# Two-layer graph attention over 4096 nodes with typed edges

A Trainium2 kernel in raw Bass, and a series of changes to it. Each change is traced through the code, then its result is given.

The kernel runs as hand-synchronized blocks for preparation, layer 0, the step between the layers, layer 1 and the final projection. In layer 0, four target blocks of 1024 columns are walked in eight units of 512 source rows, each unit split into two halves. The vector engine clips the raw codes into a two-slot `code` buffer and builds the masked weights `t0`. The tensor engine transposes codes into `tp` and accumulates numerators and denominators in `u_ps`, while the scalar engine copies the transposed codes out, stores them and squares the codes to decide which program the later layers run. Counting semaphores with initial credits (`squared`, `transposed`, `t_ready`, `multiplied`, `codes_stored`) and plain counts (`code_ready`, `codes_out`) order the reuse of the slots.

## The inputs

The reference program's inputs, by name, type and shape:

~~~text
x: float32 [4096, 64]
adj: int32 [4096, 4096]
L0_gnn_W: float32 [64, 64]
L0_gnn_a: float32 [128, 1]
L1_gnn_Qw: float32 [64, 512]
L1_gnn_Qb: float32 [512]
L1_gnn_Kw: float32 [64, 512]
L1_gnn_Kb: float32 [512]
L1_gnn_Vw: float32 [64, 512]
L1_gnn_Vb: float32 [512]
L1_gnn_a: float32 [8, 1024, 8]
L1_gnn_Pw: float32 [512, 64]
L1_gnn_Pb: float32 [64]
~~~

## The kernel

This version passes the check below. Parts that the changes do not touch are left out, as marked.

~~~python
from contextlib import ExitStack
import concourse.bass as bass
from concourse import mybir
F32 = mybir.dt.float32
BF16 = mybir.dt.bfloat16
I8 = mybir.dt.int8
I32 = mybir.dt.int32
ALU = mybir.AluOpType
ACT = mybir.ActivationFunctionType
AX = mybir.AxisListType
P = 128
N = 4096
F = 64
NT = N // P
H = 8
TYPES = 8
KINDS = TYPES + 1
KH = KINDS * H
D1 = F * H
DC = D1 // P
SLOPE0 = 0.01
SLOPE1 = 0.2
EPS = 1e-5
LIMIT = 80.0
IB0 = 1024
IT0 = IB0 // P
UNIT = 512
UNITS = N // UNIT
HALF_J = 2
HALVES = 2 * UNITS
NB0 = N // IB0
RAW = 4
CAPPED = (1, 0)
CAP = 2.0 ** 120
BANK = 512
IB1 = 2048
NB1 = N // IB1
HG = 4
GROUPS = H // HG
VISITS = NB1 * GROUPS
PAIRS = HG // 2
UNROLL = 4
STEPS = NT // UNROLL
class Shared:
    pass
def gat_program(nc, x, xT, adj, w0, w0T, a12, qwT, qb, kwT, kb, vwT, vb, a_cat, pw, pb, out):
    ctx = ExitStack()
    g = Shared()
    g.ctx = ctx
    g.x, g.xT, g.adj, g.w0, g.w0T, g.a12, g.out = x, xT, adj, w0, w0T, a12, out
    g.qwT, g.qb, g.kwT, g.kb, g.vwT, g.vb, g.a_cat, g.pw, g.pb = qwT, qb, kwT, kb, vwT, vb, a_cat, pw, pb
    def dram(name, shape, dt):
        return nc.dram_tensor(name, shape, dt).ap()
    g.codes_dram = dram("codes_t", (N, N), I8)
    g.r0_dram = dram("r0_row", (NT, P), F32)
    g.r_dram = dram("r_rows", (KH, N), F32)
    g.c_dram = dram("c_rows", (KH, N), F32)
    g.acc_dram = dram("acc_t", (VISITS * KINDS, P, PAIRS, IB1), F32)
    with ctx:
        def sb(name, shape, dt, stack=ctx):
            return stack.enter_context(nc.sbuf_tensor(name, shape, dt))
        def sem(name):
            return ctx.enter_context(nc.semaphore(name))
        g.sb, g.sem = sb, sem
        g.ident = sb("ident", [P, P], F32)
        g.ident_b = sb("ident_b", [P, P], BF16)
        g.ones = sb("ones", [P, P], F32)
        g.neg_kind = sb("neg_kind", [P, KINDS], F32)
        g.minus_half = sb("minus_half", [P, 1], F32)
        g.g_fold = sb("g_fold", [P, 2 * KH], F32)
        g.vp_fold = sb("vp_fold", [P, H // 2, 2 * F + 2], F32)
        g.out_bias = sb("out_bias", [P, F], F32)
        g.general = sb("general", [1, 1], I32)
        g.x_sb = sb("x_sb", [P, NT, F], F32)
        g.u_all = sb("u0_all", [P, 2, N], F32)
        g.w0_twice = sb("w0_twice", [P, F], F32)
        g.den_rows = sb("den_rows", [P, 1], F32)
        g.hsum = sb("hsum", [P, F], F32)
        g.off_sum = sb("off_sum", [P, NB0 * UNITS], F32)
        with ExitStack() as first:
            g.tau0 = sb("tau0", [P, NT], F32, first)
            g.x0_w = sb("x0_w", [P, NT, F], F32, first)
            g.w0_rep = sb("w0_rep", [P, NT, 32], F32, first)
            g.r0_bc = sb("r0_bc", [P, N], F32, first)
            g.raw = sb("raw", [P, RAW, IT0, UNIT], I32, first)
            g.raw_loaded = [sem(f"raw_loaded{n}") for n in range(RAW)]
            prepare(nc, g)
            layer0(nc, g)
        g.x1 = sb("x1", [P, NT, F], F32)
        g.x1_one = sb("x1_one", [P, NT * F], F32)
        g.tau = sb("tau", [P, NT * KH], F32)
        g.w_exp = sb("w_exp", [P, NT * KH], F32)
        between(nc, g)
        layer1(nc, g)
        final(nc, g)
class Chain:
    def __init__(self, eng, semaphore):
        self.eng, self.semaphore, self.count = eng, semaphore, 0
    def __call__(self, instruction):
        self.count += 1
        instruction.then_inc(self.semaphore, 1)
        self.eng.wait_ge(self.semaphore, self.count)
def over_rows(ap, shape):
    return ap.unsqueeze(1).to_broadcast(shape)
def over_columns(ap, shape):
    return ap.unsqueeze(2).to_broadcast(shape)
def load_adj(sp, g, b, u):
    rows = g.adj[bass.ds(b * IB0, IB0), u * UNIT:(u + 1) * UNIT]
    sp.dma_start(g.raw[:, u % RAW, :, :], rows.rearrange("(t p) j -> p t j", p=P)).then_inc(g.raw_loaded[u % RAW], 16)
def either(eng, g, program):
    flag = eng.value_load(g.general[0:1, 0:1], min_val=0, max_val=1)
    with eng.If(flag != 0):
        program(KINDS)
    with eng.Else():
        program(2)
def prepare(nc, g):
# ... lines 117 to 127 left out
    NP = H // 2
    with ExitStack() as local:
# ... lines 130 to 151 left out
        ps = [local.enter_context(nc.psum_tensor(f"prep_ps{i}", [P, BANK], F32)) for i in range(8)]
# ... lines 153 to 166 left out
        def _(sp):
            for dst, src in first_inputs:
                sp.dma_start(dst, src).then_inc(loaded, 16)
            for u in range(RAW):
                load_adj(sp, g, 0, u)
            sp.wait_ge(r_copied, 1)
            sp.dma_start(g.r0_dram, r0T[:]).then_inc(r_stored, 16)
            sp.wait_ge(r_stored, 16)
            row = g.r0_dram.rearrange("t p -> (t p)").unsqueeze(0)
            sp.dma_start(r0_bc[:], row.to_broadcast([P, N])).then_inc(r_bcast, 16)
            sp.wait_ge(r_bcast, 16)
        @block.gpsimd
        def _(pool):
            pool.memset(g.ident[:], 0.0).then_inc(consts, 1)
            pool.memset(g.ident_b[:], 0.0).then_inc(consts, 1)
            pool.wait_ge(consts, 2)
            for m in (g.ident, g.ident_b):
                pool.affine_select(out=m[:], in_=m[:], compare_op=ALU.not_equal, fill=1.0, base=0,
                                   pattern=[[-1, P]], channel_multiplier=1).then_inc(consts, 1)
            pool.memset(g.ones[:], 1.0).then_inc(consts, 1)
            pool.memset(g.minus_half[:], -0.5).then_inc(consts, 1)
            for k in range(KINDS):
                code = k if k < TYPES else -1
                pool.memset(g.neg_kind[:, k:k + 1], float(-code)).then_inc(consts, 1)
        CONSTS = 6 + KINDS
        @block.scalar
        def _(act):
            with nc.allow_non_contiguous_dma(reason="biases of one column"):
                for dst, src in weights:
                    act.dma_start(dst, src).then_inc(w_loaded, 16)
            act.wait_ge(expo_ready, 1)
            nc.scalar.activation(r0[:], expo[:, 0, :], ACT.Exp).then_inc(exps_done, 1)
            nc.scalar.activation(tau0[:], expo[:, 1, :], ACT.Exp).then_inc(exps_done, 1)
            nc.scalar.activation(w_0[:], expo[:, 2, :], ACT.Exp).then_inc(exps_done, 1)
        @block.vector
        def _(dve):
# ... lines 203 to 232 left out
            for s in range(2):
                cols = slice(s * F, (s + 1) * F - 1)
                nc.vector.tensor_tensor(qk_d[:, :, cols], qk_m[:, :, 0:F - 1],
                                        qk_m[:, :, F - 1:F].to_broadcast([P, 2 * DC, F - 1]),
# ... lines 237 to 248 left out
            for s in range(2):
                rows = slice(s * F, (s + 1) * F)
                step(nc.vector.tensor_copy(g.vp_fold[rows, :, s * F:(s + 1) * F],
                                           ps[3][rows, 0:NP * F].rearrange("p (q c) -> p q c", q=NP)))
                step(nc.vector.tensor_copy(
                    g.vp_fold[rows, :, 2 * F + s:2 * F + s + 1],
                    over_rows(g.ident[rows, (s + 1) * F - 1:(s + 1) * F], [F, NP, 1])))
            step(nc.vector.tensor_copy(g.out_bias[:], ps[4][:, 0:F]))
        @block.tensor
        def _(pe):
# ... lines 259 to 277 left out
            nc.tensor.matmul(ps[7][:, 0:F], xsum[:], g.w0_twice[0:F, :], start=True, stop=True).then_inc(pe_hsum, 1)
            pe.wait_ge(w_loaded, 16 * len(weights))
            pe.wait_ge(fold_in, H + 5)
            for s in range(2):
                for d in range(DC):
                    nc.tensor.matmul(ps[2][:, s * TYPES * H:(s + 1) * TYPES * H], qk_d[:, s * DC + d, :],
                                     a_sb[:, s * DC + d, :], start=(d == 0), stop=(d == DC - 1))
            for h in range(H):
                rows = slice((h % 2) * F, (h % 2 + 1) * F)
                nc.tensor.matmul(ps[3][rows, (h // 2) * F:(h // 2 + 1) * F], vwT_d[:, h, :], pw_sb[:, h, :],
                                 start=True, stop=True)
            nc.tensor.matmul(ps[4][:, 0:F], g.ones[0:1, :], pb_sb[:], start=True, stop=False)
            for h in range(H):
                last = nc.tensor.matmul(ps[4][:, 0:F], vb_bc[:, h, :], pw_sb[:, h, :], start=False,
                                        stop=(h == H - 1))
            last.then_inc(pe_fold, 1)
def layer0(nc, g):
    sem = g.sem
    code_ready = sem("code_ready")
    squared = sem("squared")
    transposed = sem("transposed")
    dense_ready = sem("dense_ready")
    t_ready = sem("t0_ready")
    multiplied = sem("multiplied")
    codes_out = sem("codes_out")
    codes_stored = [sem(f"codes_stored{n}") for n in range(2)]
    cap_ready = sem("cap_ready")
    u_copied = sem("u_copied")
    CREDIT = 4
    T_CREDIT = 2 * HALF_J
    DENSE = 2 * HALF_J - sum(CAPPED)
    with ExitStack() as local:
        code = g.sb("code", [P, 2, IT0, UNIT], BF16, local)
        junk = g.sb("junk", [P, IT0 * UNIT], BF16, local)
        dense = g.sb("dense", [P, HALF_J, IB0], F32, local)
        t0 = g.sb("t0", [P, 2, HALF_J, IB0], F32, local)
        code_t = g.sb("code_t", [P, 2, HALF_J, IB0], I8, local)
        cap = g.sb("cap", [P, IB0], BF16, local)
        tp = local.enter_context(nc.psum_tensor("tp", [P, 2, HALF_J, IB0], BF16))
        u_ps = local.enter_context(nc.psum_tensor("u_ps", [P, 2, IB0], F32))
        block = local.enter_context(nc.Block())
        @block.sync
        def _(sp):
            def load_block(b, first):
                for u in range(first, UNITS):
                    sp.wait_ge(code_ready, b * UNITS + (u + 1 - RAW))
                    load_adj(sp, g, b, u)
            load_block(0, RAW)
            with sp.Fori(1, NB0) as b:
                load_block(b, 0)
        @block.vector
        def _(dve):
            dve.sem_inc(t_ready, T_CREDIT)
            def clip(b, u):
                unit = b * UNITS + u
                dve.wait_ge(g.raw_loaded[u % RAW], b * (16 * UNITS // RAW) + 16 * (u // RAW + 1))
                dve.wait_ge(squared, unit + 1)
                dve.wait_ge(transposed, 2 * unit + 2)
                nc.vector.tensor_scalar(code[:, u % 2, :, :].rearrange("p t j -> p (t j)"),
                                        g.raw[:, u % RAW, :, :].rearrange("p t j -> p (t j)"),
                                        float(TYPES - 1), -1.0, ALU.min, ALU.max).then_inc(code_ready, 1)
            def block_of_targets(b, last_block):
                for u in range(UNITS):
                    unit = b * UNITS + u
                    for n in range(2):
                        half = (b * UNITS + u) * 2 + n
                        row = g.r0_bc[:, bass.ds(b * IB0, IB0)]
                        by_code = HALF_J - CAPPED[n]
                        for a in range(by_code):
                            jt = (u * 2 + n) * HALF_J + a
                            dve.wait_ge(t_ready, half * HALF_J + (T_CREDIT - HALF_J + a + 1))
                            nc.vector.tensor_scalar(dense[:, a, :], row, g.tau0[:, jt:jt + 1], None,
                                                    ALU.max).then_inc(dense_ready, 1)
                        dve.wait_ge(codes_out, half + 1)
                        dve.wait_ge(multiplied, half + 1)
                        for a in range(by_code):
                            dve.wait_ge(dense_ready, unit * DENSE + n * (HALF_J - CAPPED[0]) + a + 1)
                            nc.vector.scalar_tensor_tensor(t0[:, n, a, :], code_t[:, n, a, :], 0.0, dense[:, a, :],
                                                           ALU.is_gt, ALU.mult).then_inc(t_ready, 1)
                        if CAPPED[n]:
                            jt = (u * 2 + n) * HALF_J + by_code
                            dve.wait_ge(cap_ready, unit + 1)
                            nc.vector.scalar_tensor_tensor(t0[:, n, by_code, :], row, g.tau0[:, jt:jt + 1], cap[:],
                                                           ALU.max, ALU.min).then_inc(t_ready, 1)
                        if n == 0 and u + 1 < UNITS:
                            clip(b, u + 1)
                        elif n == 0 and not last_block:
                            clip(b + 1, 0)
            clip(0, 0)
            with dve.Fori(0, NB0 - 1) as b:
                block_of_targets(b, False)
            block_of_targets(NB0 - 1, True)
        @block.scalar
        def _(act):
            act.sem_inc(squared, 2)
            for n in range(2):
                act.sem_inc(codes_stored[n], 16)
            with act.Fori(0, NB0) as b:
                for u in range(UNITS):
                    unit = b * UNITS + u
                    for n in range(2):
                        half = unit * 2 + n
                        act.wait_ge(transposed, half + 1 + CREDIT)
                        act.wait_ge(codes_stored[n], 16 * unit + 16)
                        act.wait_ge(t_ready, half * HALF_J + HALF_J)
                        nc.scalar.activation(code_t[:, n, :, :].rearrange("p a i -> p (a i)"),
                                             tp[:, n, :, :].rearrange("p a i -> p (a i)"),
                                             ACT.Copy).then_inc(codes_out, 1)
                        if CAPPED[n]:
                            nc.scalar.activation(cap[:], tp[:, n, HALF_J - 1, :], ACT.Relu,
                                                 scale=CAP).then_inc(cap_ready, 1)
                        if n == 1:
                            nc.scalar.activation(junk[:], code[:, u % 2, :, :].rearrange("p t j -> p (t j)"),
                                                 ACT.Square, bias=g.minus_half[:],
                                                 accum_out=g.off_sum[:, bass.ds(unit, 1)]).then_inc(squared, 1)
                        act.wait_ge(codes_out, half + 1)
                        rows = (u * 2 + n) * HALF_J * P
                        dst = g.codes_dram[rows:rows + HALF_J * P, bass.ds(b * IB0, IB0)]
                        act.dma_start(dst.rearrange("(a p) i -> p a i", p=P),
                                      code_t[:, n, :, :]).then_inc(codes_stored[n], 16)
                act.wait_ge(multiplied, b * HALVES + HALVES + 2)
                for s in range(2):
                    nc.scalar.activation(g.u_all[:, s, bass.ds(b * IB0, IB0)], u_ps[:, s, :],
                                         ACT.Copy).then_inc(u_copied, 1)
            for n in range(2):
                act.wait_ge(codes_stored[n], 16 * (NB0 * UNITS + 1))
        @block.tensor
        def _(pe):
            pe.sem_inc(transposed, CREDIT)
            pe.sem_inc(multiplied, 2)
            def transpose(b, u, n):
                half = (b * UNITS + u) * 2 + n
                if n == 0:
                    pe.wait_ge(code_ready, b * UNITS + u + 1)
                if not isinstance(half, int) or half >= 2:
                    pe.wait_ge(codes_out, half - 1)
                    if CAPPED[n]:
                        pe.wait_ge(cap_ready, b * UNITS + u)
                for a in range(HALF_J):
                    for t in range(IT0):
                        j = (n * HALF_J + a) * P
                        last = nc.tensor.transpose(tp[:, n, a, t * P:(t + 1) * P], code[:, u % 2, t, j:j + P],
                                                   g.ident_b[:])
                last.then_inc(transposed, 1)
            def multiply(b, u, n):
                half = (b * UNITS + u) * 2 + n
                if u == 0 and n == 0 and (not isinstance(b, int) or b >= 1):
                    pe.wait_ge(u_copied, 2 * b)
                pe.wait_ge(t_ready, half * HALF_J + (T_CREDIT + HALF_J))
                jt = (u * 2 + n) * HALF_J
                for c in range(0, IB0, BANK):
                    for a in range(HALF_J):
                        nc.tensor.matmul(u_ps[a * F:(a + 1) * F, 0, c:c + BANK], g.x0_w[:, jt + a, :],
                                         t0[:, n, a, c:c + BANK], start=(jt == 0), stop=(jt == NT - HALF_J))
                for c in range(0, IB0, BANK):
                    for a in range(HALF_J):
                        r = (jt + a) % 4 * 32
                        last = nc.tensor.matmul(u_ps[r:r + 32, 1, c:c + BANK], g.w0_rep[:, jt + a, :],
                                                t0[:, n, a, c:c + BANK], start=(jt < 4), stop=(jt >= NT - 4))
                last.then_inc(multiplied, 1)
            order = [(u, n) for u in range(UNITS) for n in range(2)]
            def block_of_targets(b, last_block):
                for m, (u, n) in enumerate(order):
                    if m + 2 < HALVES:
                        transpose(b, *order[m + 2])
                    elif not last_block:
                        transpose(b + 1, 0, n)
                    multiply(b, u, n)
            transpose(0, 0, 0)
            transpose(0, 0, 1)
            block_of_targets(0, False)
            with pe.Fori(1, NB0 - 1) as b:
                block_of_targets(b, False)
            block_of_targets(NB0 - 1, True)
def between(nc, g):
    sem = g.sem
    dve_step, tables_step = sem("between_dve_step"), sem("tables_dve_step")
    elu_in, elu_exp = sem("elu_in"), sem("elu_exp")
    centered, squares, var_ready, root = sem("centered0"), sem("squares0"), sem("var0"), sem("root0")
    ones_set, one_copied = sem("ones_set"), sem("x1_one_copied")
    x1_ready, xT_made, xT_copied = sem("x1_ready"), sem("x1T_made"), sem("x1T_copied")
    s_made, s_copied = sem("s_made"), sem("s_copied")
    max_ready, max_made, beta_diag, beta_made = sem("b_max"), sem("b_maxT"), sem("beta_diag"), sem("beta_made")
    expo_ready, exps_done = sem("expo1_ready"), sem("exps1_done")
    rows_made, rows_copied, rows_stored = sem("rows_made"), sem("rows_copied"), sem("rows_stored")
    flag_max, flag_row = sem("flag_max"), sem("flag_row")
    den_made, num_made = sem("den_made"), sem("num_made")
    TG = BANK // P
    BANKS = 7
    with ExitStack() as local:
        z = g.sb("z", [P, NT], F32, local)
        den = g.sb("den", [P, NT], F32, local)
        rec = g.sb("rec", [P, NT], F32, local)
        ha = g.sb("ha", [P, NT, F], F32, local)
        hb = g.sb("hb", [P, NT, F], F32, local)
        x1T = g.sb("x1T", [P, N // 2], F32, local)
        s12_all = g.sb("s12", [P, NT * 2 * KH], F32, local)
        b_max = g.sb("b_max", [P, KH], F32, local)
        beta_col = g.sb("beta_col", [KH, 1], F32, local)
        beta_d = g.sb("beta_d", [KH, KH], F32, local)
        beta_r = g.sb("beta_r", [P, KH], F32, local)
# ... lines 479 to 485 left out
        ps_all = local.enter_context(nc.psum_tensor("mid_ps", [P, 8, BANK], F32))
# ... lines 487 to 489 left out
        den0 = ps_all[:, num_banks, 0:NT]
        block = local.enter_context(nc.Block())
        x1_one = g.x1_one[:].rearrange("p (t c) -> p t c", c=F)
        def tables(kinds):
            wide = kinds * H
            def table(ap):
                return ap[:, 0:NT * wide].rearrange("p (t c) -> p t c", c=wide)
            s12 = s12_all[:, 0:NT * 2 * wide].rearrange("p (t s c) -> p t s c", s=2, c=wide)
            return wide, s12, table(e_r_all), table(e_t_all), table(e_c_all)
        def score_groups(wide):
            tiles = min(BANK // (2 * wide), 8)
            return [(odd, t, min(tiles, NT // 2 - t)) for t in range(0, NT // 2, tiles) for odd in range(2)]
        def row_groups(wide):
            tiles = 8 if 8 * wide <= P else 1
            return tiles, NT // (tiles * TG)
        @block.gpsimd
        def _(pool):
            pool.memset(x1_one[:, :, F - 1:F], 1.0).then_inc(ones_set, 1)
        @block.vector
        def _(dve):
            step = Chain(dve, dve_step)
            nc.vector.tensor_reduce(off_max[:], g.off_sum[:], AX.X, ALU.max).then_inc(flag_max, 1)
            dve.wait_ge(den_made, 1)
            step(nc.vector.tensor_scalar(z[:], den0, 0.0, None, ALU.is_equal))
            step(nc.vector.scalar_tensor_tensor(den[:], z[:], float(N), den0, ALU.mult, ALU.add))
            step(nc.vector.reciprocal(rec[:], den[:]))
            step(nc.vector.tensor_tensor(ha[:], over_rows(g.hsum[:], [P, NT, F]), over_columns(z[:], [P, NT, F]),
                                         ALU.mult))
            dve.wait_ge(num_made, 1)
            step(nc.vector.tensor_tensor(ha[:], ha[:], num0, ALU.add))
            nc.vector.tensor_tensor(ha[:], ha[:], over_columns(rec[:], [P, NT, F]), ALU.mult).then_inc(elu_in, 1)
            dve.wait_ge(elu_in, 1)
            step(nc.vector.tensor_reduce(off_row[:], ps[7][0:1, BANK - P:BANK], AX.X, ALU.max))
            quiet = float(IT0 * UNIT) / 4.0
            nc.vector.tensor_scalar(g.general[:], off_row[:], quiet, None, ALU.is_gt).then_inc(flag_row, 1)
            dve.wait_ge(elu_exp, 1)
            step(nc.vector.scalar_tensor_tensor(ha[:], ha[:], 0.0, g.x_sb[:], ALU.max, ALU.add))
            dve.wait_ge(elu_exp, 2)
            step(nc.vector.scalar_tensor_tensor(ha[:], hb[:], -1.0, ha[:], ALU.add, ALU.add))
            step(nc.vector.tensor_reduce(z[:], ha[:], AX.X, ALU.add))
            step(nc.vector.tensor_scalar(z[:], z[:], 1.0 / F, None, ALU.mult))
            nc.vector.tensor_tensor(ha[:], ha[:], over_columns(z[:], [P, NT, F]), ALU.subtract).then_inc(centered, 1)
            dve.wait_ge(squares, 1)
            step(nc.vector.tensor_reduce(den[:], hb[:], AX.X, ALU.add))
            nc.vector.tensor_scalar(den[:], den[:], 1.0 / F, EPS, ALU.mult, ALU.add).then_inc(var_ready, 1)
            dve.wait_ge(root, 1)
            step(nc.vector.reciprocal(rec[:], rec[:]))
            nc.vector.tensor_tensor(g.x1[:], ha[:], over_columns(rec[:], [P, NT, F]), ALU.mult).then_inc(x1_ready, 1)
            for n in range(NT // 2 // TG):
                dve.wait_ge(xT_made, n + 1)
                nc.vector.tensor_copy(x1T[:, n * BANK:(n + 1) * BANK], ps[n]).then_inc(xT_copied, 1)
            dve.wait_ge(flag_row, 1)
            def program(kinds):
                step = Chain(dve, tables_step)
                wide, s12, e_r, e_t, e_c = tables(kinds)
                by_parity = s12_all[:, 0:NT * 2 * wide].rearrange("p (t o c) -> p t o c", o=2, c=2 * wide)
                for n, (odd, first, m) in enumerate(score_groups(wide)):
                    dve.wait_ge(s_made, n + 1)
                    nc.vector.tensor_copy(by_parity[:, first:first + m, odd, :],
                                          ps[n % BANKS][:, 0:m * 2 * wide].rearrange("p (t c) -> p t c", t=m)
                                          ).then_inc(s_copied, 1)
                dve.wait_ge(s_copied, len(score_groups(wide)))
                nc.vector.tensor_reduce(b_max[:, 0:wide], s12[:, :, 1, :].rearrange("p t c -> p c t"), AX.X,
                                        ALU.max).then_inc(max_ready, 1)
                dve.wait_ge(max_made, 1)
                step(nc.vector.tensor_reduce(beta_col[0:wide, :], ps[7][0:wide, 0:P], AX.X, ALU.max))
                nc.vector.tensor_scalar(beta_d[0:wide, 0:wide], g.ident[0:wide, 0:wide], beta_col[0:wide, :], None,
# ... lines 557 to 567 left out
                for k in range(kinds):
                    cols = slice(k * H, (k + 1) * H)
                    step(nc.vector.tensor_tensor(e_c[:, :, cols], e_c[:, :, cols], m_max[:], ALU.subtract))
                step(nc.vector.tensor_scalar(s12[:, :, 0, :], e_r, 0.0, None, ALU.max))
# ... lines 572 to 580 left out
        def _(act):
            act.wait_ge(elu_in, 1)
            nc.scalar.activation(hb[:], ha[:], ACT.Relu, scale=-1.0).then_inc(elu_exp, 1)
            act.wait_ge(elu_exp, 1)
            nc.scalar.activation(hb[:], hb[:], ACT.Exp, scale=-1.0).then_inc(elu_exp, 1)
            act.wait_ge(centered, 1)
            nc.scalar.activation(hb[:], ha[:], ACT.Square).then_inc(squares, 1)
            act.wait_ge(var_ready, 1)
            nc.scalar.activation(rec[:], den[:], ACT.Sqrt).then_inc(root, 1)
            act.wait_ge(x1_ready, 1)
            nc.scalar.activation(x1_one[:, :, 0:F - 1], g.x1[:, :, 0:F - 1], ACT.Copy).then_inc(one_copied, 1)
            act.wait_ge(flag_row, 1)
            def program(kinds):
                wide, s12, e_r, e_t, e_c = tables(kinds)
                act.wait_ge(expo_ready, 1)
                nc.scalar.activation(g.tau[:, 0:NT * wide], e_t_all[:, 0:NT * wide], ACT.Exp,
                                     scale=-(1.0 - SLOPE1)).then_inc(exps_done, 1)
                nc.scalar.activation(g.w_exp[:, 0:NT * wide], e_t_all[:, 0:NT * wide], ACT.Exp).then_inc(exps_done, 1)
                act.wait_ge(expo_ready, 2)
                nc.scalar.activation(e_r, e_r, ACT.Exp).then_inc(exps_done, 1)
                nc.scalar.activation(e_c, e_c, ACT.Exp).then_inc(exps_done, 1)
            either(act, g, program)
        @block.tensor
        def _(pe):
# ... lines 605 to 623 left out
            def program(kinds):
# ... lines 625 to 627 left out
                for n, (odd, first, m) in enumerate(score_groups(wide)):
                    if n >= BANKS:
                        pe.wait_ge(s_copied, n - BANKS + 1)
                    half = slice(odd * F, (odd + 1) * F)
                    for t in range(m):
                        last = nc.tensor.matmul(ps[n % BANKS][:, t * 2 * wide:(t + 1) * 2 * wide],
                                                x1T[half, (first + t) * P:(first + t + 1) * P], folded[half, :, :],
                                                start=True, stop=True)
                    last.then_inc(s_made, 1)
# ... lines 637 to 655 left out
        def _(sp):
            sp.wait_ge(flag_row, 1)
            def program(kinds):
                wide = kinds * H
                tiles, groups = row_groups(wide)
                for s, dst in enumerate((g.r_dram, g.c_dram)):
                    sp.wait_ge(rows_copied, (s + 1) * groups)
                    by_tile = dst[0:wide, :].rearrange("k (m t i) -> t k m i", t=tiles, i=P)
                    for t in range(tiles):
                        src = rowsT[t * wide:(t + 1) * wide, s, 0:groups * BANK].rearrange("k (m i) -> k m i", i=P)
                        sp.dma_start(by_tile[t], src).then_inc(rows_stored, 16)
                sp.wait_ge(rows_stored, 2 * tiles * 16)
            either(sp, g, program)
def layer1(nc, g):
# ... lines 670 to 681 left out
    T_CREDIT = UNROLL * HG
    P_CREDIT = UNROLL * PAIRS
    FACTORS_AT = 4
    with ExitStack() as local:
        rows = g.sb("rows", [P, HG, IB1], F32, local)
        factors = g.sb("factors", [P, PAIRS, IB1], F32, local)
        u_sb = g.sb("u1_sb", [P, PAIRS, IB1], F32, local)
# ... lines 689 to 694 left out
        u_ps = local.enter_context(nc.psum_tensor("u1_ps", [P, PAIRS, IB1], F32))
# ... lines 696 to 711 left out
        def _(sp):
            sp.sem_inc(sums_stored, 16)
            def program(kinds):
                def load_codes(v, s, number):
                    b = v // GROUPS
                    for n in range(UNROLL):
                        sp.wait_ge(mask_ready, number * UNROLL + n + 1)
                        src = g.codes_dram[bass.ds((s * UNROLL + n) * P, P), bass.ds(b * IB1, IB1)]
                        sp.dma_start(codes[:, n, :], src).then_inc(codes_loaded[n], 16)
                def store_sums(p):
                    sp.wait_ge(weighed, p * PAIRS + PAIRS)
                    dst = g.acc_dram[bass.ds(p, 1), :, :, :].rearrange("v p q i -> (v p) (q i)")
                    sp.dma_start(dst, u_sb[:].rearrange("p q i -> p (q i)")).then_inc(sums_stored, 16)
                def one_pass(v, k, p, first=False):
                    b, group = v // GROUPS, v % GROUPS
                    for h in range(HG):
                        sp.wait_ge(t_ready, p * (NT * HG) + (T_CREDIT - HG + h + 1))
                        src = g.r_dram[bass.ds(k * H + group * HG + h, 1), bass.ds(b * IB1, IB1)]
                        sp.dma_start(rows[:, h, :], src.to_broadcast([P, IB1])).then_inc(rows_loaded[h], 16)
                    with sp.Fori(1, FACTORS_AT) as s:
                        load_codes(v, s, p * STEPS + s)
                    if not first:
                        store_sums(p - 1)
                    for q in range(PAIRS):
                        for s in range(2):
                            src = g.c_dram[bass.ds(k * H + group * HG + (2 * q + s), 1), bass.ds(b * IB1, IB1)]
                            sp.dma_start(factors[s * F:(s + 1) * F, q, :],
                                         src.to_broadcast([F, IB1])).then_inc(factors_loaded, 16)
# ... lines 740 to 750 left out
        def _(act):
            act.sem_inc(mask_ready, UNROLL)
            def program(kinds):
                wide = kinds * H
                def set_kind(k, number):
                    nc.scalar.activation(kind[:], g.neg_kind[:, bass.ds(k, 1)], ACT.Copy).then_inc(kind_set, 1)
                    act.wait_ge(kind_set, number + 1)
                def make_masks(v, k, s, number):
                    for n in range(UNROLL):
                        tile = number * UNROLL + n
                        act.wait_ge(pairs_done, tile * PAIRS + PAIRS)
                        act.wait_ge(t_ready, tile * HG + HG)
                        act.wait_ge(mask_ready, tile + (UNROLL - 1))
                        act.wait_ge(codes_loaded[n], 16 * number + 16)
                        nc.scalar.activation(off_kind[:, n % 2, :], codes[:, n, :], ACT.Square,
                                             bias=kind[:]).then_inc(mask_square, 1)
                        for h in range(HG):
                            col = (s * UNROLL + n) * wide + k * H + (v % GROUPS) * HG + h
                            last = nc.scalar.activation(x_w[:, n, h, :], g.x1_one[:, bass.ds((s * UNROLL + n) * F, F)],
                                                        ACT.Copy, scale=g.w_exp[:, bass.ds(col, 1)])
                        last.then_inc(w_ready, 1)
                        act.wait_ge(mask_square, tile + 1)
                        nc.scalar.activation(mask[:, n, :], off_kind[:, n % 2, :], ACT.Relu, bias=1.0,
                                             scale=-1.0).then_inc(mask_ready, 1)
                def one_pass(v, k, p):
                    with act.Fori(1, STEPS) as s:
                        make_masks(v, k, s, p * STEPS + s)
                    last_kind = isinstance(k, int) and k == kinds - 1
                    k_next = 0 if last_kind else k + 1
                    set_kind(k_next, p + 1)
                    make_masks(v + 1 if last_kind else v, k_next, 0, (p + 1) * STEPS)
                set_kind(0, 0)
                make_masks(0, 0, 0, 0)
                passes(act, kinds, one_pass)
            either(act, g, program)
        @block.vector
        def _(dve):
            dve.sem_inc(t_ready, T_CREDIT)
            def program(kinds):
                wide = kinds * H
                def one_pass(v, k, p):
                    def step(s, first):
                        for n in range(UNROLL):
                            tile = p * NT + s * UNROLL + n
                            dve.wait_ge(mask_ready, tile + 1 + UNROLL)
                            for h in range(HG):
                                q = h // 2
                                if h % 2 == 0:
                                    dve.wait_ge(pairs_done, tile * PAIRS + (P_CREDIT - PAIRS + q + 1))
                                if first and n == 0:
                                    dve.wait_ge(rows_loaded[h], 16 * p + 16)
                                col = (s * UNROLL + n) * wide + k * H + (v % GROUPS) * HG + h
                                nc.vector.scalar_tensor_tensor(
                                    t1[:, q, h % 2, :], rows[:, h, :], g.tau[:, bass.ds(col, 1)], mask[:, n, :],
                                    ALU.max, ALU.mult).then_inc(t_ready, 1)
                    step(0, True)
                    with dve.Fori(1, STEPS) as s:
                        step(s, False)
                    dve.wait_ge(factors_loaded, (p + 1) * (16 * HG))
                    dve.wait_ge(sums_stored, p * 16 + 16)
                    for q in range(PAIRS):
                        dve.wait_ge(pairs_done, p * (NT * PAIRS) + (P_CREDIT + (NT - 1) * PAIRS + q + 1))
                        nc.vector.tensor_tensor(u_sb[:, q, :], u_ps[:, q, :], factors[:, q, :],
                                                ALU.mult).then_inc(weighed, 1)
                passes(dve, kinds, one_pass)
            either(dve, g, program)
        @block.tensor
        def _(pe):
            pe.sem_inc(pairs_done, P_CREDIT)
            def program(kinds):
                def multiply(tile, p, n, first, last_tile):
                    pe.wait_ge(w_ready, tile + 1)
                    for q in range(PAIRS):
                        pe.wait_ge(t_ready, tile * HG + (T_CREDIT + 2 * q + 2))
                        if first and (not isinstance(p, int) or p >= 1):
                            pe.wait_ge(weighed, p * PAIRS - PAIRS + q + 1)
                        for c in range(0, IB1, BANK):
                            for s in range(2):
                                last = nc.tensor.matmul(u_ps[s * F:(s + 1) * F, q, c:c + BANK],
                                                        x_w[:, n, 2 * q + s, :], t1[:, q, s, c:c + BANK],
                                                        start=first, stop=last_tile)
                        last.then_inc(pairs_done, 1)
                def one_pass(v, k, p, first=False):
                    for n in range(UNROLL):
                        multiply(p * NT + n, p, n, n == 0, False)
                    with pe.Fori(1, STEPS - 1) as s:
                        for n in range(UNROLL):
                            multiply(p * NT + s * UNROLL + n, p, n, False, False)
                    for n in range(UNROLL):
                        multiply(p * NT + ((STEPS - 1) * UNROLL + n), p, n, False, n == UNROLL - 1)
                passes(pe, kinds, one_pass, peel_first=True)
            either(pe, g, program)
def final(nc, g):
# ... lines 844 to 850 left out
    ITC = 2
    CHUNKS = NT // ITC
    SLOTS = 2
    HP = H // 2
    WIDE = 256
    with ExitStack() as local:
# ... lines 857 to 864 left out
        ps = local.enter_context(nc.psum_tensor("fin_ps", [P, SLOTS, ITC * HP, WIDE], F32))
        block = local.enter_context(nc.Block())
        @block.sync
        def _(sp):
            def program(kinds):
                for c in range(CHUNKS):
                    b, i = divmod(c * ITC * P, IB1)
                    if c >= SLOTS:
                        sp.wait_ge(projected, c - SLOTS + 1)
                    for group in range(GROUPS):
                        p = (b * GROUPS + group) * kinds
                        for q in range(PAIRS):
                            src = g.acc_dram[p:p + kinds, :, q, i:i + ITC * P].rearrange("k p i -> p k i")
                            sp.dma_start(sums[:, c % SLOTS, 0:kinds, group * PAIRS + q, :],
                                         src).then_inc(sums_loaded[c % SLOTS], 16)
            either(sp, g, program)
            sp.wait_ge(out_ready, 1)
            sp.dma_start(g.out.rearrange("(t p) c -> p t c", p=P), o[:]).then_inc(out_stored, 16)
            sp.wait_ge(out_stored, 16)
        @block.tensor
        def _(pe):
            def program(kinds):
                for c in range(CHUNKS):
                    n = c % SLOTS
                    pe.wait_ge(sums_loaded[n], 16 * HP * (c // SLOTS + 1))
                    if c >= SLOTS:
                        pe.wait_ge(divided, c - SLOTS + 1)
                    for t in range(ITC):
                        for q in range(HP):
                            for k in range(kinds):
                                last = nc.tensor.matmul(ps[:, n, t * HP + q, 0:2 * F + 2],
                                                        sums[:, n, k, q, t * P:(t + 1) * P], g.vp_fold[:, q, :],
                                                        start=(k == 0), stop=(k == kinds - 1))
                    last.then_inc(projected, 1)
            either(pe, g, program)
        @block.vector
        def _(dve):
            def add_heads(c):
                dve.wait_ge(divided, c + 1)
                nc.vector.tensor_reduce(o[:, c * ITC:(c + 1) * ITC, :],
                                        y[:, c % SLOTS, :, :, :].rearrange("p t h c -> p t c h"), AX.X,
                                        ALU.add).then_inc(y_read, 1)
# ... lines 907 to 935 left out
        def _(act):
            act.wait_ge(centered, 1)
            nc.scalar.activation(sq[:], o[:], ACT.Square).then_inc(squares, 1)
            act.wait_ge(var_ready, 1)
            nc.scalar.activation(rec[:], var[:], ACT.Sqrt).then_inc(root, 1)
def kernel(**inputs):
# ... lines 942 to 944 left out
    def laid(a):
        return np.ascontiguousarray(a)
# ... lines 947 to 958 left out
    args = {name: nc.dram_tensor(f"in_{name}", a.shape, mybir.dt.from_np(a.dtype), kind="ExternalInput").ap()
            for name, a in arrays.items()}
    out = nc.dram_tensor("out_nodes", (N, F), F32, kind="ExternalOutput").ap()
# ... lines 962 to 965 left out
~~~

## The check

Each version is built for the chip and then run in the instruction-level simulator with its race detector on. The run must end, and the outputs must be finite and agree with the reference within bounds. A version can fail by a data race (a PSUM bank conflict among them), a semaphore race, a deadlock, NaN or inf, wrong values, a read of memory that it has not written, or a refusal by the build. The simulator fills memory that was never written with NaN and refuses most reads of bytes that still belong to an earlier tile.

## Change 1, to the kernel above

~~~diff
--- before.py
+++ after.py
@@ -76,7 +76,7 @@
         g.w0_twice = sb("w0_twice", [P, F], F32)
         g.den_rows = sb("den_rows", [P, 1], F32)
         g.hsum = sb("hsum", [P, F], F32)
-        g.off_sum = sb("off_sum", [P, NB0 * UNITS], F32)
+        g.off_sum = sb("off_sum", [P, NB0 * HALVES], F32)
         with ExitStack() as first:
             g.tau0 = sb("tau0", [P, NT], F32, first)
             g.x0_w = sb("x0_w", [P, NT, F], F32, first)
@@ -308,7 +308,7 @@
     DENSE = 2 * HALF_J - sum(CAPPED)
     with ExitStack() as local:
         code = g.sb("code", [P, 2, IT0, UNIT], BF16, local)
-        junk = g.sb("junk", [P, IT0 * UNIT], BF16, local)
+        junk = g.sb("junk", [P, IT0 // 2 * UNIT], BF16, local)
         dense = g.sb("dense", [P, HALF_J, IB0], F32, local)
         t0 = g.sb("t0", [P, 2, HALF_J, IB0], F32, local)
         code_t = g.sb("code_t", [P, 2, HALF_J, IB0], I8, local)
@@ -331,7 +331,7 @@
             def clip(b, u):
                 unit = b * UNITS + u
                 dve.wait_ge(g.raw_loaded[u % RAW], b * (16 * UNITS // RAW) + 16 * (u // RAW + 1))
-                dve.wait_ge(squared, unit + 1)
+                dve.wait_ge(squared, 2 * unit + 2)
                 dve.wait_ge(transposed, 2 * unit + 2)
                 nc.vector.tensor_scalar(code[:, u % 2, :, :].rearrange("p t j -> p (t j)"),
                                         g.raw[:, u % RAW, :, :].rearrange("p t j -> p (t j)"),
@@ -369,7 +369,7 @@
             block_of_targets(NB0 - 1, True)
         @block.scalar
         def _(act):
-            act.sem_inc(squared, 2)
+            act.sem_inc(squared, 4)
             for n in range(2):
                 act.sem_inc(codes_stored[n], 16)
             with act.Fori(0, NB0) as b:
@@ -386,10 +386,10 @@
                         if CAPPED[n]:
                             nc.scalar.activation(cap[:], tp[:, n, HALF_J - 1, :], ACT.Relu,
                                                  scale=CAP).then_inc(cap_ready, 1)
-                        if n == 1:
-                            nc.scalar.activation(junk[:], code[:, u % 2, :, :].rearrange("p t j -> p (t j)"),
-                                                 ACT.Square, bias=g.minus_half[:],
-                                                 accum_out=g.off_sum[:, bass.ds(unit, 1)]).then_inc(squared, 1)
+                        rows = slice(n * IT0 // 2, (n + 1) * IT0 // 2)
+                        nc.scalar.activation(junk[:], code[:, u % 2, rows, :].rearrange("p t j -> p (t j)"),
+                                             ACT.Square, bias=g.minus_half[:],
+                                             accum_out=g.off_sum[:, bass.ds(half, 1)]).then_inc(squared, 1)
                         act.wait_ge(codes_out, half + 1)
                         rows = (u * 2 + n) * HALF_J * P
                         dst = g.codes_dram[rows:rows + HALF_J * P, bass.ds(b * IB0, IB0)]
@@ -419,7 +419,7 @@
                         last = nc.tensor.transpose(tp[:, n, a, t * P:(t + 1) * P], code[:, u % 2, t, j:j + P],
                                                    g.ident_b[:])
                 last.then_inc(transposed, 1)
-            def multiply(b, u, n):
+            def add_numerators(b, u, n):
                 half = (b * UNITS + u) * 2 + n
                 if u == 0 and n == 0 and (not isinstance(b, int) or b >= 1):
                     pe.wait_ge(u_copied, 2 * b)
@@ -429,6 +429,8 @@
                     for a in range(HALF_J):
                         nc.tensor.matmul(u_ps[a * F:(a + 1) * F, 0, c:c + BANK], g.x0_w[:, jt + a, :],
                                          t0[:, n, a, c:c + BANK], start=(jt == 0), stop=(jt == NT - HALF_J))
+            def add_denominators(b, u, n):
+                jt = (u * 2 + n) * HALF_J
                 for c in range(0, IB0, BANK):
                     for a in range(HALF_J):
                         r = (jt + a) % 4 * 32
@@ -438,11 +440,12 @@
             order = [(u, n) for u in range(UNITS) for n in range(2)]
             def block_of_targets(b, last_block):
                 for m, (u, n) in enumerate(order):
+                    add_numerators(b, u, n)
                     if m + 2 < HALVES:
                         transpose(b, *order[m + 2])
                     elif not last_block:
                         transpose(b + 1, 0, n)
-                    multiply(b, u, n)
+                    add_denominators(b, u, n)
             transpose(0, 0, 0)
             transpose(0, 0, 1)
             block_of_targets(0, False)
@@ -520,7 +523,7 @@
             nc.vector.tensor_tensor(ha[:], ha[:], over_columns(rec[:], [P, NT, F]), ALU.mult).then_inc(elu_in, 1)
             dve.wait_ge(elu_in, 1)
             step(nc.vector.tensor_reduce(off_row[:], ps[7][0:1, BANK - P:BANK], AX.X, ALU.max))
-            quiet = float(IT0 * UNIT) / 4.0
+            quiet = float(IT0 // 2 * UNIT) / 4.0
             nc.vector.tensor_scalar(g.general[:], off_row[:], quiet, None, ALU.is_gt).then_inc(flag_row, 1)
             dve.wait_ge(elu_exp, 1)
             step(nc.vector.scalar_tensor_tensor(ha[:], ha[:], 0.0, g.x_sb[:], ALU.max, ALU.add))
~~~

The change computes the `Square` sums once per half, each into a half-sized `junk` and its own `off_sum` column, rescales `squared` and `quiet`, and issues `add_numerators` before the next transpose and `add_denominators` after it. Two things are to be checked: whether consecutive `Square` writes to `junk` are ordered, and whether the tensor engine's `t_ready` wait ahead of `transpose` can always be met.

`junk` is one slot of 2048 elements, and every half writes all of it. Half 0 issues the `code_t` copy, the `Relu` into `cap`, the `Square`, and then `act.wait_ge(codes_out, half + 1)`. The count it waits for is raised by the copy, which stands in front of the `Square`. Half 1 then waits for `transposed` 6, `codes_stored[1]` 16 and `t_ready` 4: the first two transposes and two credits. The scalar engine never waits on `squared`. Nothing therefore shows the half-0 `Square` complete when half 1 issues its own into the same `junk`, and the two writes race. The Trainium skill's PSUM page calls the ScalarE queue strict FIFO, and no line reads `junk`, so on a chip no value would suffer; the check still counts the race.

`add_numerators` waits for `t_ready` at 2 * half + 6, the credit of 4 plus all writes through its own half. Those need transposes through that half, issued two halves earlier, and never the transpose that follows the wait. That place holds.

Verdict: it fails with a data race.

Result: the version failed with a data race.

~~~text
RaceCondition: Single-core race (core 0)
WRITE(junk) without proper synchronization with prior op WRITE(junk) which is Activation instruction #15, but this WRITE is only synchronized with Activation instructions through #13.
Prior Instruction I-1007 : ACT Activation out=[dt.bfloat16@junk_set:[[2048, 128], [1, 2048]], dt.float32@off_sum_set:R[Activation_tmp_1005][[64, 128], [1, 1]]] in=[dt.bfloat16@code_set:[[8192, 128], [1, 2048]], dt.float32@minus_half_set:[[1, 128], [1, 1]], 1, 0] func=ActivationFunctionType.Square  update:S[squared]++1
[cut]
~~~

## Change 2, to the kernel above

~~~diff
--- before.py
+++ after.py
@@ -76,7 +76,7 @@
         g.w0_twice = sb("w0_twice", [P, F], F32)
         g.den_rows = sb("den_rows", [P, 1], F32)
         g.hsum = sb("hsum", [P, F], F32)
-        g.off_sum = sb("off_sum", [P, NB0 * UNITS], F32)
+        g.off_sum = sb("off_sum", [P, NB0 * HALVES], F32)
         with ExitStack() as first:
             g.tau0 = sb("tau0", [P, NT], F32, first)
             g.x0_w = sb("x0_w", [P, NT, F], F32, first)
@@ -308,7 +308,7 @@
     DENSE = 2 * HALF_J - sum(CAPPED)
     with ExitStack() as local:
         code = g.sb("code", [P, 2, IT0, UNIT], BF16, local)
-        junk = g.sb("junk", [P, IT0 * UNIT], BF16, local)
+        junk = g.sb("junk", [P, 2, IT0 // 2 * UNIT], BF16, local)
         dense = g.sb("dense", [P, HALF_J, IB0], F32, local)
         t0 = g.sb("t0", [P, 2, HALF_J, IB0], F32, local)
         code_t = g.sb("code_t", [P, 2, HALF_J, IB0], I8, local)
@@ -331,7 +331,7 @@
             def clip(b, u):
                 unit = b * UNITS + u
                 dve.wait_ge(g.raw_loaded[u % RAW], b * (16 * UNITS // RAW) + 16 * (u // RAW + 1))
-                dve.wait_ge(squared, unit + 1)
+                dve.wait_ge(squared, 2 * unit + 2)
                 dve.wait_ge(transposed, 2 * unit + 2)
                 nc.vector.tensor_scalar(code[:, u % 2, :, :].rearrange("p t j -> p (t j)"),
                                         g.raw[:, u % RAW, :, :].rearrange("p t j -> p (t j)"),
@@ -369,7 +369,7 @@
             block_of_targets(NB0 - 1, True)
         @block.scalar
         def _(act):
-            act.sem_inc(squared, 2)
+            act.sem_inc(squared, 4)
             for n in range(2):
                 act.sem_inc(codes_stored[n], 16)
             with act.Fori(0, NB0) as b:
@@ -419,7 +419,7 @@
                         last = nc.tensor.transpose(tp[:, n, a, t * P:(t + 1) * P], code[:, u % 2, t, j:j + P],
                                                    g.ident_b[:])
                 last.then_inc(transposed, 1)
-            def multiply(b, u, n):
+            def add_numerators(b, u, n):
                 half = (b * UNITS + u) * 2 + n
                 if u == 0 and n == 0 and (not isinstance(b, int) or b >= 1):
                     pe.wait_ge(u_copied, 2 * b)
@@ -429,6 +429,8 @@
                     for a in range(HALF_J):
                         nc.tensor.matmul(u_ps[a * F:(a + 1) * F, 0, c:c + BANK], g.x0_w[:, jt + a, :],
                                          t0[:, n, a, c:c + BANK], start=(jt == 0), stop=(jt == NT - HALF_J))
+            def add_denominators(b, u, n):
+                jt = (u * 2 + n) * HALF_J
                 for c in range(0, IB0, BANK):
                     for a in range(HALF_J):
                         r = (jt + a) % 4 * 32
@@ -438,11 +440,12 @@
             order = [(u, n) for u in range(UNITS) for n in range(2)]
             def block_of_targets(b, last_block):
                 for m, (u, n) in enumerate(order):
+                    add_numerators(b, u, n)
                     if m + 2 < HALVES:
                         transpose(b, *order[m + 2])
                     elif not last_block:
                         transpose(b + 1, 0, n)
-                    multiply(b, u, n)
+                    add_denominators(b, u, n)
             transpose(0, 0, 0)
             transpose(0, 0, 1)
             block_of_targets(0, False)
@@ -520,7 +523,7 @@
             nc.vector.tensor_tensor(ha[:], ha[:], over_columns(rec[:], [P, NT, F]), ALU.mult).then_inc(elu_in, 1)
             dve.wait_ge(elu_in, 1)
             step(nc.vector.tensor_reduce(off_row[:], ps[7][0:1, BANK - P:BANK], AX.X, ALU.max))
-            quiet = float(IT0 * UNIT) / 4.0
+            quiet = float(IT0 // 2 * UNIT) / 4.0
             nc.vector.tensor_scalar(g.general[:], off_row[:], quiet, None, ALU.is_gt).then_inc(flag_row, 1)
             dve.wait_ge(elu_exp, 1)
             step(nc.vector.scalar_tensor_tensor(ha[:], ha[:], 0.0, g.x_sb[:], ALU.max, ALU.add))
~~~

The change widens `off_sum`, gives `junk` two slots, doubles the `squared` credit and threshold, halves `quiet` and splits `multiply` around the transpose, while the `Square` activation keeps its form. Two things are to be checked: whether `squared` can reach `2 * unit + 2` before each `clip`, and whether every column of `off_sum` that the reduction into `off_max` reads has been written.

The `Square` stays under `if n == 1:` and adds 1 to `squared` per unit, on a credit of 4. The wait in `clip` asks for 2 * unit + 2, so for 2 * unit - 2 finished Squares. Before `clip` of a unit, only the Squares of the earlier units can run, which are `unit` in number. Units 0, 1 and 2 ask for at most 2 and pass.

Unit 3 asks for 8, and units 0 to 2 bring `squared` to 4 + 3 = 7. The eighth count is the `Square` of unit 3. The scalar engine must first pass half 6, where it waits for `transposed` 11 and finds 4 + 6 = 10. The tensor engine has half 6 next and waits for `code_ready` 4, with 3 clips done. The fourth clip is the one the vector engine is holding, so the circle is closed.

`off_sum` now has 64 columns, and `bass.ds(unit, 1)` writes columns 0 to 31. The reduction over `g.off_sum[:]` would read 32 unwritten columns, a second fault, but `between` runs after `layer0`, which never ends.

Verdict: it deadlocks.

Result: the version deadlocked.

~~~text
DeadlockException: Deadlock detected!
simulate(): machine quiescent with 5 timeline(s) still parked — deadlock:
  Core 0: DVE waits for ACT, ACT waits for PE, PE waits for DVE.
  The program has branches, so an instruction said to be still to come may never run.
  Core 0: DVE is stuck at I-528 (EventSemaphore, just before kernel.py:336): squared (Sem127) is 7 and must be >= 8. ACT I-1023 (Activation, kernel.py:390) adds 1 on each pass of its loop, and ACT is stuck in that loop at I-14510; 7 more instructions would add to it.
  Core 0: ACT is stuck at I-14510 (FusedRegOps, just before kernel.py:383): transposed (Sem128) is 10 and must be >= 11. PE I-1541 (Matmult, kernel.py:419) would add 1, but comes 16 instructions after I-1525, where PE is stuck; 41 more instructions would add to it.
[cut]
~~~

## Change 3, to the kernel above

~~~diff
--- before.py
+++ after.py
@@ -331,7 +331,7 @@
             def clip(b, u):
                 unit = b * UNITS + u
                 dve.wait_ge(g.raw_loaded[u % RAW], b * (16 * UNITS // RAW) + 16 * (u // RAW + 1))
-                dve.wait_ge(squared, unit + 1)
+                dve.wait_ge(squared, 2 * unit + 2)
                 dve.wait_ge(transposed, 2 * unit + 2)
                 nc.vector.tensor_scalar(code[:, u % 2, :, :].rearrange("p t j -> p (t j)"),
                                         g.raw[:, u % RAW, :, :].rearrange("p t j -> p (t j)"),
~~~

The change raises the threshold of the `squared` wait in `clip` from `unit + 1` to `2 * unit + 2`, and leaves the credit and the increments of that semaphore as they are. Two things are to be checked: whether the `Square` activations that can finish before a given `clip` bring `squared` to the threshold, and whether `clip` overwrites a slot of `code` only after its earlier readers.

`squared` starts at 2, and one `Square` per unit, in the unit's second half, adds 1. `clip(0, 0)` asks for 2 and passes on the credit. It raises `code_ready` to 1, the tensor engine transposes halves 0 and 1, and `transposed` reaches 4 + 2 = 6. The scalar engine handles both halves, and the `Square` of unit 0 brings `squared` to 3.

`clip(0, 1)` asks for 2 * 1 + 2 = 4. The missing count belongs to the `Square` of unit 1, in half 3. The scalar engine reaches half 2 first and waits there for `transposed` 7. The tensor engine's `transpose` of half 2 waits for `code_ready` 2, and that count comes from `clip(0, 1)` itself. All three engines wait in a circle.

For the slots, `code[:, 1]` has no earlier reader at this clip. In general `transposed` at 2 * unit + 2, less the credit of 4, covers both halves of unit - 2, and the raised `squared` count asks for more Squares than slot reuse needs. No early overwrite is possible, but the loop stops at its second clip.

Verdict: it deadlocks.

Result: the version deadlocked.

~~~text
DeadlockException: Deadlock detected!
simulate(): machine quiescent with 5 timeline(s) still parked — deadlock:
  Core 0: DVE waits for ACT, ACT waits for PE, PE waits for DVE.
  The program has branches, so an instruction said to be still to come may never run.
  Core 0: DVE is stuck at I-430 (EventSemaphore, just before kernel.py:336): squared (Sem127) is 3 and must be >= 4. ACT I-1023 (Activation, kernel.py:390) adds 1 on each pass of its loop, and ACT is stuck in that loop at I-14500; 7 more instructions would add to it.
  Core 0: ACT is stuck at I-14500 (FusedRegOps, just before kernel.py:383): transposed (Sem128) is 6 and must be >= 7. PE I-1428 (Matmult, kernel.py:419) would add 1, but comes 16 instructions after I-1412, where PE is stuck; 45 more instructions would add to it.
[cut]
~~~

## Change 4, to the kernel above

~~~diff
--- before.py
+++ after.py
@@ -76,7 +76,7 @@
         g.w0_twice = sb("w0_twice", [P, F], F32)
         g.den_rows = sb("den_rows", [P, 1], F32)
         g.hsum = sb("hsum", [P, F], F32)
-        g.off_sum = sb("off_sum", [P, NB0 * UNITS], F32)
+        g.off_sum = sb("off_sum", [P, NB0 * HALVES], F32)
         with ExitStack() as first:
             g.tau0 = sb("tau0", [P, NT], F32, first)
             g.x0_w = sb("x0_w", [P, NT, F], F32, first)
@@ -308,7 +308,7 @@
     DENSE = 2 * HALF_J - sum(CAPPED)
     with ExitStack() as local:
         code = g.sb("code", [P, 2, IT0, UNIT], BF16, local)
-        junk = g.sb("junk", [P, IT0 * UNIT], BF16, local)
+        junk = g.sb("junk", [P, 2, IT0 // 2 * UNIT], BF16, local)
         dense = g.sb("dense", [P, HALF_J, IB0], F32, local)
         t0 = g.sb("t0", [P, 2, HALF_J, IB0], F32, local)
         code_t = g.sb("code_t", [P, 2, HALF_J, IB0], I8, local)
@@ -331,7 +331,7 @@
             def clip(b, u):
                 unit = b * UNITS + u
                 dve.wait_ge(g.raw_loaded[u % RAW], b * (16 * UNITS // RAW) + 16 * (u // RAW + 1))
-                dve.wait_ge(squared, unit + 1)
+                dve.wait_ge(squared, 2 * unit + 2)
                 dve.wait_ge(transposed, 2 * unit + 2)
                 nc.vector.tensor_scalar(code[:, u % 2, :, :].rearrange("p t j -> p (t j)"),
                                         g.raw[:, u % RAW, :, :].rearrange("p t j -> p (t j)"),
@@ -369,7 +369,7 @@
             block_of_targets(NB0 - 1, True)
         @block.scalar
         def _(act):
-            act.sem_inc(squared, 2)
+            act.sem_inc(squared, 4)
             for n in range(2):
                 act.sem_inc(codes_stored[n], 16)
             with act.Fori(0, NB0) as b:
@@ -386,10 +386,10 @@
                         if CAPPED[n]:
                             nc.scalar.activation(cap[:], tp[:, n, HALF_J - 1, :], ACT.Relu,
                                                  scale=CAP).then_inc(cap_ready, 1)
-                        if n == 1:
-                            nc.scalar.activation(junk[:], code[:, u % 2, :, :].rearrange("p t j -> p (t j)"),
-                                                 ACT.Square, bias=g.minus_half[:],
-                                                 accum_out=g.off_sum[:, bass.ds(unit, 1)]).then_inc(squared, 1)
+                        rows = slice(n * IT0 // 2, (n + 1) * IT0 // 2)
+                        nc.scalar.activation(junk[:, n, :], code[:, u % 2, rows, :].rearrange("p t j -> p (t j)"),
+                                             ACT.Square, bias=g.minus_half[:],
+                                             accum_out=g.off_sum[:, bass.ds(half, 1)]).then_inc(squared, 1)
                         act.wait_ge(codes_out, half + 1)
                         rows = (u * 2 + n) * HALF_J * P
                         dst = g.codes_dram[rows:rows + HALF_J * P, bass.ds(b * IB0, IB0)]
@@ -419,7 +419,7 @@
                         last = nc.tensor.transpose(tp[:, n, a, t * P:(t + 1) * P], code[:, u % 2, t, j:j + P],
                                                    g.ident_b[:])
                 last.then_inc(transposed, 1)
-            def multiply(b, u, n):
+            def add_numerators(b, u, n):
                 half = (b * UNITS + u) * 2 + n
                 if u == 0 and n == 0 and (not isinstance(b, int) or b >= 1):
                     pe.wait_ge(u_copied, 2 * b)
@@ -429,6 +429,8 @@
                     for a in range(HALF_J):
                         nc.tensor.matmul(u_ps[a * F:(a + 1) * F, 0, c:c + BANK], g.x0_w[:, jt + a, :],
                                          t0[:, n, a, c:c + BANK], start=(jt == 0), stop=(jt == NT - HALF_J))
+            def add_denominators(b, u, n):
+                jt = (u * 2 + n) * HALF_J
                 for c in range(0, IB0, BANK):
                     for a in range(HALF_J):
                         r = (jt + a) % 4 * 32
@@ -438,11 +440,12 @@
             order = [(u, n) for u in range(UNITS) for n in range(2)]
             def block_of_targets(b, last_block):
                 for m, (u, n) in enumerate(order):
+                    add_numerators(b, u, n)
                     if m + 2 < HALVES:
                         transpose(b, *order[m + 2])
                     elif not last_block:
                         transpose(b + 1, 0, n)
-                    multiply(b, u, n)
+                    add_denominators(b, u, n)
             transpose(0, 0, 0)
             transpose(0, 0, 1)
             block_of_targets(0, False)
@@ -520,7 +523,7 @@
             nc.vector.tensor_tensor(ha[:], ha[:], over_columns(rec[:], [P, NT, F]), ALU.mult).then_inc(elu_in, 1)
             dve.wait_ge(elu_in, 1)
             step(nc.vector.tensor_reduce(off_row[:], ps[7][0:1, BANK - P:BANK], AX.X, ALU.max))
-            quiet = float(IT0 * UNIT) / 4.0
+            quiet = float(IT0 // 2 * UNIT) / 4.0
             nc.vector.tensor_scalar(g.general[:], off_row[:], quiet, None, ALU.is_gt).then_inc(flag_row, 1)
             dve.wait_ge(elu_exp, 1)
             step(nc.vector.scalar_tensor_tensor(ha[:], ha[:], 0.0, g.x_sb[:], ALU.max, ALU.add))
~~~

The change computes the `Square` sums once per half, each into its own slot of `junk` and column of `off_sum`, rescales `squared` and `quiet`, and splits `multiply` into two functions around the transpose. Two things are to be checked: whether successive `Square` writes to one slot of `junk` are ordered, and whether the tensor engine's `t_ready` wait ahead of `transpose` can always be met.

`junk` has two slots of 2048 elements, and a half writes slot `n`, so half h + 2 rewrites the slot of half h. Between them, half h + 1 issues its `code_t` copy behind the first `Square` and then executes `act.wait_ge(codes_out, half + 1)` for that copy. On ScalarE's strict FIFO queue this puts the first `Square` before the next one on its slot. The 64 halves fill the 64 columns of `off_sum`.

`add_numerators` waits for `t_ready` at 2 * half + 6, the credit plus the writes through its own half. Those need `codes_out` of that half, whose transposes were issued two halves earlier, and `multiplied` through half - 2. For `n == 1` they follow the clip of unit + 1, which needs transposes and Squares only through half 2 * unit - 1. None needs the transpose behind the wait. The transposes write `tp`, not `u_ps`, and the Trainium skill's TensorE page states that matmuls complete in program order, so `multiplied`, raised by the last denominator matmul, also covers the numerators.

Verdict: it passes the check.

Result: the version passed the check.

## Change 5, on top of change 4

~~~diff
--- before.py
+++ after.py
@@ -440,7 +440,6 @@
             order = [(u, n) for u in range(UNITS) for n in range(2)]
             def block_of_targets(b, last_block):
                 for m, (u, n) in enumerate(order):
-                    add_numerators(b, u, n)
                     if m + 2 < HALVES:
                         transpose(b, *order[m + 2])
                     elif not last_block:
~~~

The change removes the call of `add_numerators` from `block_of_targets`, which leaves the transpose and `add_denominators` in each half. Two things are to be checked: whether the waits on `t_ready` and `u_copied` that the remaining matmuls need are still executed, and whether `u_ps[:, 0, :]` holds the accumulated numerators when the scalar engine copies it into `g.u_all`.

The version it starts from holds the tensor engine's layer-0 waits on `u_copied` and `t_ready` only in `add_numerators`; `add_denominators` has none. With the call gone, neither wait is executed. In half 0 the preceding `transpose` of unit 1 waits for `code_ready` 2, which `clip(0, 1)` raises behind the half-0 writes of `t0`, so those reads are covered.

In half 1 the preceding `transpose` is that of half 3, with `n` equal to 1. It has no `code_ready` wait, only `codes_out` 2. The scalar engine makes that copy after `t_ready` 4, the bare credit. The vector engine writes `t0[:, 1, 0, :]` after `clip(0, 1)` and after `codes_out` 2, so the tensor engine has no evidence of it. The denominator matmul's read of `t0[:, n, a, c:c + BANK]` races with that write.

The scalar engine also copies `u_ps[:, s, :]` for `s` equal to 0. The only matmuls into that plane stand in `add_numerators`, so it holds no numerators. This second fault comes after all 16 halves of block 0, far behind the race in half 1.

Verdict: it fails with a data race.

Result: the version failed with a data race.

~~~text
RaceCondition: Single-core race (core 0)
READ(t0) without proper synchronization with prior op WRITE(t0) which is DVE instruction #45, but this READ is only synchronized with DVE instructions through #42.
Prior Instruction I-449 : DVE TensorScalarPtr wait:S[dense_ready]>=R[DVE_tmp_446] out=[dt.float32@t0_set+2048:[[4096, 128], [1, 1024]]] in=[dt.int8@code_t_set+2048:[[4096, 128], [1, 1024]], 0, dt.float32@dense_set:[[2048, 128], [1, 1024]]] op0=AluOpType.is_gt reverse0=False op1=AluOpType.mult reverse1=False apply_transpose=False is_tensor_scalar_addr=False is_scalar_tensor_tensor=True is_tensor_tensor_scan=False negate_second_output=False  update:S[t0_ready]++1
[cut]
~~~

## Change 6, on top of change 4

~~~diff
--- before.py
+++ after.py
@@ -331,7 +331,7 @@
             def clip(b, u):
                 unit = b * UNITS + u
                 dve.wait_ge(g.raw_loaded[u % RAW], b * (16 * UNITS // RAW) + 16 * (u // RAW + 1))
-                dve.wait_ge(squared, 2 * unit + 2)
+                dve.wait_ge(squared, unit + 1)
                 dve.wait_ge(transposed, 2 * unit + 2)
                 nc.vector.tensor_scalar(code[:, u % 2, :, :].rearrange("p t j -> p (t j)"),
                                         g.raw[:, u % RAW, :, :].rearrange("p t j -> p (t j)"),
~~~

The change lowers the threshold of the `squared` wait in `clip` from `2 * unit + 2` to `unit + 1`, while the credit of 4 and the two increments per unit stay. Two things are to be checked: whether the `codes_out` waits that precede `clip` on the vector engine order it after both `Square` reads of that `code` slot, and whether the `transposed` wait covers the slot's transposes.

In the version it starts from, each half issues its `code_t` copy and then its `Square`. `clip` now asks for `squared` at unit + 1, which the credit of 4 reduces to unit - 3 half-Squares; that alone does not cover the slot's readers. The clip stands in half 2 * unit - 2, behind `dve.wait_ge(codes_out, half + 1)`, and `codes_out` has no credit. Its count of 2 * unit - 1 comes from the copy of half 2 * unit - 2. The slot was read by the Squares of unit - 2, in halves 2 * unit - 4 and 2 * unit - 3, both in front of that copy on the strict FIFO scalar queue. For unit 3 the wait is for `codes_out` 5, the copy of half 4, and the Squares of unit 1 ran in halves 2 and 3.

`dve.wait_ge(transposed, 2 * unit + 2)`, less the credit of 4, covers halves 0 to 2 * unit - 3. For unit 3 that is halves 0 to 3, which include both halves of unit 1. The clip overwrites its slot after all earlier readers, and the lower threshold cannot stop progress.

Verdict: it passes the check.

Result: the version passed the check.
